# A change to a kernel

A Trainium2 kernel in raw Bass for eight cores. Each change is traced through the code before it is run; then its result is given, and at the end why.

## The inputs

From the reference program:

~~~python
kernel_name = 'mk_prb_d1_jaxref_1024_4d715f'
def setup_inputs(seed: int = 0):
    np.random.seed(seed)
    _w = jnp.asarray
    def _L0_attn_setup():
        import jax, jax.numpy as jnp
        import numpy as np
        NUM_HEADS = 16
        EPS = 1e-05
        key = jax.random.key(seed)
        ks = jax.random.split(key, 9)
        B, S, D = (2, 2048, 1024)
        s = 1.0 / np.sqrt(D)
        return {'x': jax.random.normal(ks[0], (B, S, D), dtype=jnp.float32), 'Wq': jax.random.uniform(ks[1], (D, D), jnp.float32, -s, s), 'bq': jax.random.uniform(ks[2], (D,), jnp.float32, -s, s), 'Wk': jax.random.uniform(ks[3], (D, D), jnp.float32, -s, s), 'bk': jax.random.uniform(ks[4], (D,), jnp.float32, -s, s), 'Wv': jax.random.uniform(ks[5], (D, D), jnp.float32, -s, s), 'bv': jax.random.uniform(ks[6], (D,), jnp.float32, -s, s), 'Wo': jax.random.uniform(ks[7], (D, D), jnp.float32, -s, s), 'bo': jax.random.uniform(ks[8], (D,), jnp.float32, -s, s)}
    _L0_attn_in = _L0_attn_setup()
    def _L0_ffn_setup():
        import jax, jax.numpy as jnp
        import numpy as np
        LN_EPS = 1e-12
        key = jax.random.key(seed)
        ks = jax.random.split(key, 8)
        B, S, H, I, E = (4, 2048, 1024, 4096, 8)
        sH = 1.0 / np.sqrt(H)
        sI = 1.0 / np.sqrt(I)
        return {'hidden_states': jax.random.normal(ks[0], (B, S, H), dtype=jnp.float32), 'Wr': jax.random.uniform(ks[1], (E, H), jnp.float32, -sH, sH), 'W1': jax.random.uniform(ks[2], (E, H, I), jnp.float32, -sH, sH), 'b1': jax.random.uniform(ks[3], (E, I), jnp.float32, -sH, sH), 'Wo': jax.random.uniform(ks[4], (I, H), jnp.float32, -sI, sI), 'bo': jax.random.uniform(ks[5], (H,), jnp.float32, -sI, sI), 'gamma': jnp.ones((H,), jnp.float32), 'beta': jnp.zeros((H,), jnp.float32)}
    _L0_ffn_in = _L0_ffn_setup()
    _d = {
        "L0_attn_x": _L0_attn_in["x"],
        "L0_attn_Wq": _L0_attn_in["Wq"],
        "L0_attn_bq": _L0_attn_in["bq"],
        "L0_attn_Wk": _L0_attn_in["Wk"],
        "L0_attn_bk": _L0_attn_in["bk"],
        "L0_attn_Wv": _L0_attn_in["Wv"],
        "L0_attn_bv": _L0_attn_in["bv"],
        "L0_attn_Wo": _L0_attn_in["Wo"],
        "L0_attn_bo": _L0_attn_in["bo"],
        "L0_ffn_Wr": _L0_ffn_in["Wr"],
        "L0_ffn_W1": _L0_ffn_in["W1"],
        "L0_ffn_b1": _L0_ffn_in["b1"],
        "L0_ffn_Wo": _L0_ffn_in["Wo"],
        "L0_ffn_bo": _L0_ffn_in["bo"],
        "L0_ffn_gamma": _L0_ffn_in["gamma"],
        "L0_ffn_beta": _L0_ffn_in["beta"],
    }
    _x0 = _d["L0_attn_x"]
    _d["L0_attn_x"] = jax.random.normal(jax.random.fold_in(jax.random.key(seed), 1), (4, 4096, 1024), dtype=_x0.dtype)
    del _x0
    return _d
~~~

## The kernel

This version passes the check below. Parts that the changes do not touch are left out, as marked.

~~~python
import numpy as np
import ml_dtypes
from contextlib import ExitStack
import concourse.bass as bass
import concourse.mybir as mybir
from concourse.bass_utils import run_bass_kernel_spmd
F32 = mybir.dt.float32
BF16 = mybir.dt.bfloat16
I32 = mybir.dt.int32
AF = mybir.ActivationFunctionType
ALU = mybir.AluOpType
AX = mybir.AxisListType.X
BF = ml_dtypes.bfloat16
D = 1024
S = 4096
T = 2048
NE = 8
NP = 8
CAP = 288
NSLOT = NE * CAP
NBLK = NSLOT // 128
NPASS = 8
XR = 864
HR = 768
EPS1 = 1e-5
EPS3 = 1e-12
def groups_first():
    out = []
    for k in range(4):
        out.append([("Q", k), ("K", k), ("K", 4 + k), ("V", k), ("NQ", k), ("NK", k),
                    ("V", 4 + k), ("NK", 4 + k)])
    return out
def groups_fill(g):
    out = [("Q", i) for i in range(4)] + [("K", i) for i in range(8)]
    out += [("V", 0)] + [("NQ", i) for i in range(4)] + [("V", 1), ("V", 2)]
    out += [("NK", i) for i in range(4)] + [("V", 3), ("V", 4)]
    out += [("NK", i) for i in range(4, 8)] + [("V", 5), ("V", 6), ("V", 7)]
    if g == 1:
        out.append(("RT", 0))
    return out
def n_units(kind):
    return 8 if kind in ("Q", "K", "V") else 1
def base_of(g):
    return 32 * g + (1 if g >= 2 else 0)
def index_of(g):
    seq = [x for blk in groups_first() for x in blk] if g == 0 else groups_fill(g)
    return {key: base_of(g) + i for i, key in enumerate(seq)}
def fill_plan(g):
    seq = groups_fill(g + 1)
    units = [(key, u) for key in seq for u in range(n_units(key[0]))]
    weight = [6.0 if n % 32 == 0 else 1.0 for n in range(128)]
    total = sum(weight[:126])
    plan, at, acc = [], 0, 0.0
    for n in range(128):
        acc += weight[n] if n < 126 else 0.0
        upto = min(len(units), int(round(acc / total * len(units))))
        plan.append(units[at:upto])
        at = upto
    assert at == len(units)
    return plan
def build():
    nc = bass.Bass("TRN2", target_bir_lowering=False)
    x_h = nc.dram_tensor("xseq", [S, D], F32, kind="ExternalInput").ap()
    wq_h = nc.dram_tensor("wq_c", [NP, 128, 1024], F32, kind="ExternalInput").ap()
    wk_h = nc.dram_tensor("wk_c", [NP, 128, 1024], F32, kind="ExternalInput").ap()
    wv_h = nc.dram_tensor("wv_c", [NP, 128, 1024], F32, kind="ExternalInput").ap()
    wo_h = nc.dram_tensor("wo_c", [128, 8 * 1024], F32, kind="ExternalInput").ap()
    wrt_h = nc.dram_tensor("wrt_c", [128, 64], F32, kind="ExternalInput").ap()
    w1_h = nc.dram_tensor("w1_c", [NE * 16, 128, 2048], F32, kind="ExternalInput").ap()
    wo2_h = nc.dram_tensor("wo2_c", [128, 32 * 1024], F32, kind="ExternalInput").ap()
    bq_h = nc.dram_tensor("bq_t", [128, 8], F32, kind="ExternalInput").ap()
    bk_h = nc.dram_tensor("bk_t", [128, 8], F32, kind="ExternalInput").ap()
    bv_h = nc.dram_tensor("bv_t", [128, 8], F32, kind="ExternalInput").ap()
    b1_h = nc.dram_tensor("b1_t", [128, 32 * 8], F32, kind="ExternalInput").ap()
    bo_h = nc.dram_tensor("bo_b", [128, D], F32, kind="ExternalInput").ap()
    bo2_h = nc.dram_tensor("bo2_b", [128, D], F32, kind="ExternalInput").ap()
    ga_h = nc.dram_tensor("ga_b", [128, D], F32, kind="ExternalInput").ap()
    be_h = nc.dram_tensor("be_b", [128, D], F32, kind="ExternalInput").ap()
    y_h = nc.dram_tensor("y", [T, D], F32, kind="ExternalOutput").ap()
    xn_scr = nc.dram_tensor("xn_scr", [T, D], BF16, kind="Internal").ap()
    xb_scr = nc.dram_tensor("xb_scr", [T, D], F32, kind="Internal").ap()
    res_scr = nc.dram_tensor("res_scr", [T, D], F32, kind="Internal").ap()
    w1bf = nc.dram_tensor("w1bf", [NE * 16, 128, 2048], BF16, kind="Internal").ap()
    perm_g = nc.dram_tensor("perm_g", [NPASS * NSLOT, 1], I32, kind="Internal").ap()
    perm_s = nc.dram_tensor("perm_s", [NPASS * NSLOT, 1], I32, kind="Internal").ap()
# ... lines 86 to 99 left out
    tok_c = nc.inline_tensor((np.arange(16)[None, :] * 128 + np.arange(128)[:, None])
                             .astype(np.int32), name="tok_c").ap()
    ctx = ExitStack()
    with ctx:
        E = ctx.enter_context
        def sb(stack, name, cols, dt):
            return stack.enter_context(nc.sbuf_tensor(name, [128, cols], dt))
# ... lines 107 to 121 left out
        ntb = sb(ctx, "ntb", 1, F32)
        mx = sb(ctx, "mx", 12, F32)
        mq = sb(ctx, "mq", 1, F32)
        mk = sb(ctx, "mk", 1, F32)
        msw = sb(ctx, "msw", 1, F32)
        msi = sb(ctx, "msi", 1, I32)
        negm = [sb(ctx, f"negm{j}", 1, F32) for j in range(2)]
        desti = sb(ctx, "desti", 16, I32)
        tokid = sb(ctx, "tokid", 16, I32)
        npi = sb(ctx, "npi", 1, I32)
        idxg = sb(ctx, "idxg", NBLK, I32)
        idxs = sb(ctx, "idxs", NBLK, I32)
        bos = sb(ctx, "bos", D, F32)
        st_x = ExitStack()
        xnT = sb(st_x, "xnT", 8 * S, BF16)
        st_x.close()
        wo2 = sb(ctx, "wo2", 32 * 1024, BF16)
        st_a = ExitStack()
        O_u = sb(st_a, "O_u", 16 * 1024, BF16)
        wo = sb(st_a, "wo", 8 * 1024, BF16)
        st_a.close()
        st_a = ExitStack()
        xbt = [sb(st_a, f"xbt{j}", D, F32) for j in range(2)]
        bo2s = sb(st_a, "bo2s", D, F32)
        xtf = [sb(st_a, f"xtf{j}", D, F32) for j in range(2)]
        st_a.close()
        st_a = ExitStack()
        xeT = sb(st_a, "xeT", 7168, BF16)
        xe = [sb(st_a, f"xe{j}", D, BF16) for j in range(4)]
# ... lines 151 to 153 left out
        bes = sb(st_a, "bes", D, F32)
        st_a.close()
        E(nc.sbuf_tensor("ow_region", [128, 24 * 1024], BF16))
        st_w = ExitStack()
        stA = sb(st_w, "stA", 512, F32)
        stB = sb(st_w, "stB", 512, F32)
        sums = sb(st_w, "sums", 512, F32)
# ... lines 161 to 178 left out
        fills = sb(st_w, "fills", 144, I32)
        st_w.close()
        w1r = [sb(ctx, f"w1r{j}", 2048, BF16) for j in range(4)]
        st_b = ExitStack()
        KT = [None, None]
        QT = [None, None]
        V = [None, None]
        KT[0] = sb(st_b, "KT0", S, BF16)
        QT[0] = sb(st_b, "QT0", T, BF16)
        V[0] = sb(st_b, "V0", 32 * 192, BF16)
        wqkv = [sb(st_b, f"wqkv{j}", 3072, BF16) for j in range(2)]
        sqq = sb(st_b, "sqq", 2048, BF16)
        st_c = ExitStack()
        KT[1] = sb(st_c, "KT1", S, BF16)
        QT[1] = sb(st_c, "QT1", T, BF16)
        V[1] = sb(st_c, "V1", 32 * 192, BF16)
        P = [sb(st_c, f"P{j}", 1024, BF16) for j in range(4)]
        st_c.close()
        st_c = ExitStack()
        xnf = [sb(st_c, f"xnf{j}", D, F32) for j in range(2)]
        xnb = [sb(st_c, f"xnb{j}", D, BF16) for j in range(2)]
        xt = [sb(st_c, f"xt{j}", D, F32) for j in range(4)]
        st_c.close()
        st_b.close()
        st_b = ExitStack()
        hT = sb(st_b, "hT", 32 * HR, BF16)
        rt = [sb(st_b, f"rt{j}", D, F32) for j in range(4)]
        xr = [sb(st_b, f"xr{j}", D, F32) for j in range(2)]
        st_b.close()
        def ps(stack, name, cols, dt):
            return stack.enter_context(nc.psum_tensor(name, [128, cols], dt))
        pa = ExitStack()
        sc = [ps(pa, f"sc{j}", 1024, F32) for j in range(2)]
        acc = [ps(pa, f"acc{j}", 512, F32) for j in range(2)]
        fb = [ps(pa, f"fb{j}", 512, F32) for j in range(2)]
        pa.close()
        pa = ExitStack()
        tp1 = [ps(pa, f"tp1_{j}", 1024, F32) for j in range(2)]
        pb = ps(pa, "pb", 1024, BF16)
        lgp = ps(pa, "lgp", 512, F32)
        pa.close()
        pa = ExitStack()
        yp = [ps(pa, f"yp{j}", 1024, F32) for j in range(2)]
        zp = [ps(pa, f"zp{j}", 512, F32) for j in range(2)]
        xp = [ps(pa, f"xp{j}", 1024, BF16) for j in range(2)]
        pa.close()
        def sem(name):
            return E(nc.semaphore(name))
        s_cst = sem("s_cst")
        s_bos = sem("s_bos")
        s_ms = sem("s_ms")
        s_xl = [sem(f"s_xl{j}") for j in range(4)]
# ... lines 231 to 236 left out
        s_xp = sem("s_xp")
        s_rt = sem("s_rt")
        s_xb = sem("s_xb")
        s_xns = [sem(f"s_xns{j}") for j in range(2)]
        s_xbs = [sem(f"s_xbs{j}") for j in range(2)]
        s_w = [sem(f"s_w{j}") for j in range(2)]
        s_F = sem("s_F")
        s_E = sem("s_E")
        s_sqr = sem("s_sqr")
        s_ng = sem("s_ng")
        s_S = sem("s_S")
        s_P = sem("s_P")
        s_VA = sem("s_VA")
        s_V = sem("s_V")
        s_cp = sem("s_cp")
        s_O = sem("s_O")
        s_d = sem("s_d")
        s_lg = sem("s_lg")
        s_oh = sem("s_oh")
        s_dst = sem("s_dst")
        s_fl = sem("s_fl")
        s_prm = sem("s_prm")
        s_wo = sem("s_wo")
        s_w1c = [sem(f"s_w1c{j}") for j in range(4)]
        s_wo2 = sem("s_wo2")
# ... lines 262 to 290 left out
        idx = [index_of(g) for g in range(NP)]
        plans = [fill_plan(g) for g in range(NP - 1)]
        n_groups = base_of(NP)
        pos_last = {g: max(idx[g].values()) for g in range(NP)}
        def tok_col(j):
            return j
# ... lines 297 to 304 left out
        def squares_upto(g, key):
            kind, i = key
            if g == 0:
                return 3 * (i % 4) + (1 if kind == "NQ" else 2 if i < 4 else 3)
            return 12 + 3 * (g - 1) + (1 if kind == "NQ" else 2 if i < 4 else 3)
        def square_slot(g, key):
            kind, i = key
            if g == 0:
                return 0 if kind == "NQ" else 1 if i < 4 else 2
            return i % 4
        def blocks_of_step(e):
            lo = (CAP * (e - 1)) // 128 if e >= 1 else 0
            return list(range(lo, CAP * e // 128)) if e >= 1 else []
        def loads_of_step(e):
            if e + 1 >= NE:
                return []
            lo = -(-CAP * (e + 1) // 128)
            return list(range(lo, -(-CAP * (e + 2) // 128)))
        in_order = [("T", b) for b in range(3)]
        for e in range(NE + 1):
            outs = [(b, oc) for b in blocks_of_step(e) for oc in range(32)]
            for ic in range(32):
                if ic % 8 == 4 and ic // 8 >= 1 and ic // 8 - 1 < len(loads_of_step(e)):
                    in_order.append(("T", loads_of_step(e)[ic // 8 - 1]))
                in_order += [("Y", b) for b, oc in outs[ic * len(outs) // 32:(ic + 1) * len(outs) // 32]
                             if oc == 31]
        block = E(nc.Block())
        def sp_ffn_lists(sy, p):
            lo = p * NSLOT
            with nc.allow_non_contiguous_dma(reason="slot lists"):
                sy.dma_start(out=idxg[:, :], in_=perm_g[bass.ds(lo, NSLOT), :].rearrange(
                    "(b p) o -> p (b o)", p=128)).then_inc(f_ix, 16)
                sy.dma_start(out=idxs[:, :], in_=perm_s[bass.ds(lo, NSLOT), :].rearrange(
                    "(b p) o -> p (b o)", p=128)).then_inc(f_ix, 16)
        def sp_ffn_weights(sy):
            for k in range(NE * 16):
                if k >= 4:
                    sy.wait_ge(f_Z, 2 * (k - 4) + 2)
                sy.dma_start(out=w1r[k % 4][:, :], in_=w1bf[k]).then_inc(f_w[k % 4], 16)
        def meet(eng):
            eng.sem_inc(b_in, 1)
            eng.wait_ge(b_go, 1)
            eng.sem_inc(b_out, 1)
        @block.sync
        def _(sy):
            for i in range(32):
                row = (i // 2) * 128 + (T if i % 2 else 0)
                if i >= 4:
                    sy.wait_ge(s_nm, i - 3)
                sy.dma_start(out=xt[i % 4][:, :], in_=x_h[row:row + 128, :]).then_inc(s_xl[i % 4], 16)
            sy.wait_ge(s_prm, 16 * 32)
            sp_ffn_lists(sy, 0)
            sy.wait_ge(s_V, 1024)
            for tt in range(2):
                sy.dma_start(out=xr[tt][:, :], in_=x_h[tt * 128:(tt + 1) * 128, :]).then_inc(s_xr[tt], 16)
            sy.wait_ge(s_O, 32)
            for j in range(4):
                sy.wait_ge(s_w1c[j], 16 * 32)
            for k in range(4):
                sy.dma_start(out=w1r[k][:, :], in_=w1bf[k]).then_inc(f_w[k], 16)
            for tt in range(2, 16):
                sy.wait_ge(s_ox, tt - 1)
                sy.dma_start(out=xr[tt % 2][:, :],
                             in_=x_h[tt * 128:(tt + 1) * 128, :]).then_inc(s_xr[tt % 2], 16)
            sy.wait_ge(s_op, 16)
            sy.dma_start(out=gas[:, :], in_=ga_h[:, :]).then_inc(s_gb, 16)
            sy.dma_start(out=bes[:, :], in_=be_h[:, :]).then_inc(s_gb, 16)
            for k in range(4, NE * 16):
                sy.wait_ge(f_Z, 2 * (k - 4) + 2)
                sy.dma_start(out=w1r[k % 4][:, :], in_=w1bf[k]).then_inc(f_w[k % 4], 16)
            sy.wait_ge(s_dst, 1)
            n = sy.value_load(npi[0:1, 0:1])
            with sy.If(n > 1):
                with sy.Fori(1, n) as p:
                    meet(sy)
                    sp_ffn_lists(sy, p)
                    sp_ffn_weights(sy)
        def gp_gather_xe(ge, b):
            if b >= 4:
                ge.wait_ge(f_T, b - 3)
            ge.indirect_dma_start(
                out=xe[b % 4][:, :], out_offset=None, in_=xn_scr[:, :],
                in_offset=bass.IndirectOffsetOnAxis(idxg[:, b:b + 1], 0)).then_inc(f_g[b % 4], 16)
        def gp_gather_rows(ge, b):
            if b >= 2:
                ge.wait_ge(f_sc[b % 2], 16 * (b // 2))
            ge.indirect_dma_start(
                out=xb[b % 2][:, :], out_offset=None, in_=xb_scr[:, :],
                in_offset=bass.IndirectOffsetOnAxis(idxg[:, b:b + 1], 0)).then_inc(f_xb[b % 2], 16)
            ge.indirect_dma_start(
                out=rb[b % 2][:, :], out_offset=None, in_=res_scr[:, :],
                in_offset=bass.IndirectOffsetOnAxis(idxg[:, b:b + 1], 0)).then_inc(f_rb[b % 2], 16)
        def gp_beta(ge, b):
            ge.wait_ge(f_rb[b % 2], 16 * (b // 2 + 1))
            ge.tensor_tensor(out=rb[b % 2][:, :], in0=rb[b % 2][:, :], in1=bes[:, :],
                             op=ALU.add).then_inc(f_be, 1)
        def gp_scatter(ge, b):
            ge.wait_ge(f_o, b + 1)
            ge.indirect_dma_start(
                out=y_h[:, :], out_offset=bass.IndirectOffsetOnAxis(idxs[:, b:b + 1], 0),
                in_=xb[b % 2][:, :], in_offset=None,
                bounds_check=T - 1, oob_is_err=False).then_inc(f_sc[b % 2], 16)
        def gp_ffn(ge, first):
            nxt = 4
            for b in range(NBLK):
# ... lines 410 to 433 left out
        def _(ge):
            def load_w(g):
                ge.dma_start(out=wqkv[g % 2][:, 0:1024], in_=wq_h[g]).then_inc(s_w[g % 2], 16)
                ge.dma_start(out=wqkv[g % 2][:, 1024:2048], in_=wk_h[g]).then_inc(s_w[g % 2], 16)
                ge.dma_start(out=wqkv[g % 2][:, 2048:3072], in_=wv_h[g]).then_inc(s_w[g % 2], 16)
            load_w(0)
            ge.memset(V[0][:, :].rearrange("p (c s) -> p c s", s=192)[:, :, 64:128], 1.0).then_inc(s_ms, 1)
# ... lines 441 to 461 left out
            def cast_w1(k):
                if k >= 4:
                    ge.wait_ge(s_w1c[k % 4], 16 * (k // 4))
                ge.dma_start(out=w1bf[k], in_=w1_h[k]).then_inc(s_w1c[k % 4], 16)
            done = 0
            for g in range(NP):
                if g + 2 < NP:
                    ge.wait_ge(s_F, pos_last[g] + 1)
                    load_w(g + 2)
                for c in range(16):
                    if c % 4 == 0:
                        ge.wait_ge(s_P, 128 * g + 8 * c + 1)
                    cast_w1(done)
                    done += 1
# ... lines 476 to 483 left out
                if g == 2:
# ... lines 485 to 487 left out
                    ge.dma_start(out=wo[:, :], in_=wo_h[:, :]).then_inc(s_wo, 16)
            ge.wait_ge(s_F, n_groups)
            for c in range(8):
                ge.dma_start(out=wo2[:, c * 4096:(c + 1) * 4096],
# ... lines 492 to 523 left out
        def te_block_in(te, b):
            te.wait_ge(f_g[b % 4], 16 * (b // 4 + 1))
            if b >= 2:
                te.wait_ge(f_X, b - 1)
            for kc in range(8):
                ins = te.transpose(xp[b % 2][:, kc * 128:(kc + 1) * 128],
                                   xe[b % 4][:, kc * 128:(kc + 1) * 128], idb[:, :])
            ins.then_inc(f_T, 1)
        def te_hidden(te, e, ic):
            z = e * 32 + ic
# ... lines 534 to 541 left out
            for kc in range(8):
                ins = te.matmul(zp[z % 2][:, 0:CAP],
                                w1r[k % 4][:, kc * 256 + (ic % 2) * 128:kc * 256 + (ic % 2 + 1) * 128],
                                xeT[:, kc * XR + lo:kc * XR + lo + CAP],
                                start=(kc == 0), stop=(kc == 7))
            ins.then_inc(f_Z, 1)
        def te_out(te, b, ic):
            if ic == 0:
                te.wait_ge(f_G, 32 * (-(-128 * (b + 1) // CAP)))
                if b >= 2:
                    te.wait_ge(f_Ye, b - 1)
            lo = ic * HR + (b * 128) % HR
            for hb in range(2):
                ins = te.matmul(yp[b % 2][:, hb * 512:(hb + 1) * 512], hT[:, lo:lo + 128],
                                wo2[:, ic * 1024 + hb * 512:ic * 1024 + (hb + 1) * 512],
                                start=(ic == 0), stop=(ic == 31))
            if ic == 31:
                ins.then_inc(f_Y, 1)
        def te_ffn(te):
            for e in range(NE):
# ... lines 562 to 573 left out
        def _(te):
            def unit(g, key, u):
                kind, i = key
                f = idx[g][key]
                bank = fb[f % 2]
                w = wqkv[g % 2]
                if u == 0 and f >= 2:
                    te.wait_ge(s_E, f - 1)
                if kind in ("Q", "K"):
                    off = 0 if kind == "Q" else 1024
                    ins = te.matmul(bank[:, :], w[:, off + u * 128:off + (u + 1) * 128],
                                    xnT[:, u * S + i * 512:u * S + (i + 1) * 512],
                                    start=(u == 0), stop=(u == 7))
                elif kind == "V":
                    j = u // 2
                    for kc in range((u % 2) * 4, (u % 2) * 4 + 4):
                        tok = (4 * i + j) * 128
                        ins = te.matmul(bank[:, j * 128:(j + 1) * 128],
                                        xnT[:, kc * S + tok:kc * S + tok + 128],
                                        w[:, 2048 + kc * 128:2048 + (kc + 1) * 128],
                                        start=(kc == 0), stop=(kc == 7))
                elif kind == "RT":
                    te.wait_ge(s_oh, 1)
                    te.matmul(bank[:, 0:128], up[:, :], oh[:, :], start=True, stop=True)
                    ins = te.matmul(bank[:, 128:256], ones[:, :], oh[:, :], start=True, stop=True)
                else:
                    te.wait_ge(s_sqr, squares_upto(g, key))
                    sl = square_slot(g, key)
                    ins = te.matmul(bank[:, :], bones[:, :], sqq[:, sl * 512:(sl + 1) * 512],
                                    start=True, stop=True)
                if u == n_units(kind) - 1:
                    ins.then_inc(s_F, 1)
            te.wait_ge(s_cst, 16 * 15)
            first = groups_first()
            for i in range(36):
                a = i - 1
                if 0 <= a < 32:
# ... lines 611 to 618 left out
                    else:
                        if t >= 1:
                            te.wait_ge(s_xp, t)
                        for kc in range(8):
                            ins = te.transpose(pb[:, kc * 128:(kc + 1) * 128],
                                               xnb[t % 2][:, kc * 128:(kc + 1) * 128], idb[:, :])
                    ins.then_inc(s_tr, 1)
                r = i - 3
                if 0 <= r < 32 and r % 2 == 0:
                    t = r // 2
                    te.wait_ge(s_xf, t + 1)
                    for kc in range(8):
                        ins = te.matmul(lgp[:, t * 8:(t + 1) * 8],
                                        xtf[t % 2][:, kc * 128:(kc + 1) * 128],
                                        wrt[:, kc * 8:(kc + 1) * 8], start=(kc == 0), stop=(kc == 7))
                    ins.then_inc(s_rt, 1)
                if i >= 10:
                    k = (i - 10) // 8
                    if k < 3:
                        todo = first[k][(i - 10) % 8:(i - 10) % 8 + 1]
                        at_first = (i - 10) % 8 == 0
                    else:
                        todo = first[3] if i == 35 else []
                        at_first = i == 35
                    if at_first:
                        te.wait_ge(s_w[0], 48)
                        te.wait_ge(s_xo, 4 * k + 4)
                        te.wait_ge(s_xp, 4 * k + 4)
                    for key in todo:
                        for u in range(n_units(key[0])):
                            unit(0, key, u)
            seen = [0]
            def copied(f):
                if f + 1 > seen[0]:
                    te.wait_ge(s_E, f + 1)
                    seen[0] = f + 1
            def scores(n):
                g, r = divmod(n, 128)
                qt, c = divmod(r, 32)
                copied(idx[g][("Q", qt)])
                copied(idx[g][("K", c // 4)])
                if n >= 2:
                    te.wait_ge(s_P, n - 1)
                for h in range(2):
                    ins = te.matmul(sc[n % 2][:, h * 512:(h + 1) * 512],
                                    KT[g % 2][h * 64:(h + 1) * 64, c * 128:(c + 1) * 128],
                                    QT[g % 2][h * 64:(h + 1) * 64, qt * 512:(qt + 1) * 512],
                                    start=True, stop=True)
                ins.then_inc(s_S, 1)
            te.wait_ge(s_xf, 16)
            te.wait_ge(s_ms, 4)
            scores(0)
            scores(1)
            for n in range(1024):
                g, r = divmod(n, 128)
                c = r % 32
                q = n // 32
                plan = plans[g][r] if g < NP - 1 else []
                early, late = (plan[:4], plan[4:]) if c == 0 else ([], plan)
                if r == 0 and g < NP - 1:
                    te.wait_ge(s_w[(g + 1) % 2], 48 * ((g + 1) // 2 + 1))
                te.wait_ge(s_P, n + 1)
                if n + 2 < 1024:
                    scores(n + 2)
                for key, u in early:
                    unit(g + 1, key, u)
                copied(idx[g][("V", c // 4)])
                if n == 0:
                    te.wait_ge(s_lg, 1)
                if c == 0 and q >= 1:
                    te.wait_ge(s_cp, 2 * q - 1)
                ins = te.matmul(acc[0][:, :], V[g % 2][:, c * 192:c * 192 + 128], P[n % 4][:, 0:512],
                                start=(c == 0), stop=(c == 31))
                if c == 31:
                    ins.then_inc(s_VA, 1)
                if c == 0:
                    for key, u in late[:2]:
                        unit(g + 1, key, u)
                    late = late[2:]
                    if q >= 1:
                        te.wait_ge(s_cp, 2 * q)
                te.matmul(acc[1][:, :], V[g % 2][:, c * 192 + 64:c * 192 + 192], P[n % 4][:, 512:1024],
                          start=(c == 0), stop=(c == 31)).then_inc(s_V, 1)
                for key, u in late:
                    unit(g + 1, key, u)
            te.wait_ge(s_wo, 16)
            te.wait_ge(s_E, n_groups)
            te.wait_ge(s_cp, 64)
            for tt in range(16):
                te.wait_ge(s_O, 29 + tt // 4)
                if tt >= 2:
                    te.wait_ge(s_ob, tt - 1)
                else:
                    te.wait_ge(s_P, 1024)
                for g in range(8):
                    for hb in range(2):
                        ins = te.matmul(yp[tt % 2][:, hb * 512:(hb + 1) * 512],
                                        O_u[:, tt * 1024 + g * 128:tt * 1024 + (g + 1) * 128],
                                        wo[:, g * 1024 + hb * 512:g * 1024 + (hb + 1) * 512],
                                        start=(g == 0), stop=(g == 7))
                ins.then_inc(s_op, 1)
                if tt >= 13:
                    te_block_in(te, tt - 13)
# ... lines 722 to 731 left out
        def se_block_in(se, b):
            se.wait_ge(f_T, b + 1)
            view = xeT[:, 0:8 * XR].rearrange("p (k r) -> p k r", r=XR)
            src = xp[b % 2][:, :].rearrange("p (k r) -> p k r", r=128)
            lo = (b * 128) % XR
            n = min(128, XR - lo)
            if n < 128:
                se.activation(out=view[:, :, 0:128 - n], in_=src[:, :, n:128], func=AF.Copy)
            se.activation(out=view[:, :, lo:lo + n], in_=src[:, :, 0:n], func=AF.Copy).then_inc(f_X, 1)
        def se_gelu(se, e, ic):
            z = e * 32 + ic
            se.wait_ge(f_Z, z + 1)
            lo = (e * CAP) % HR
            n = min(CAP, HR - lo)
            bias = b1s[:, ic * 8 + e:ic * 8 + e + 1]
            if n < CAP:
                se.activation(out=hT[:, ic * HR:ic * HR + CAP - n], in_=zp[z % 2][:, n:CAP],
                              func=AF.Gelu, bias=bias)
            se.activation(out=hT[:, ic * HR + lo:ic * HR + lo + n], in_=zp[z % 2][:, 0:n],
                          func=AF.Gelu, bias=bias).then_inc(f_G, 1)
        def se_ffn(se):
            for e in range(NE):
                ins_b = loads_of_step(e)
                for ic in range(32):
                    se_gelu(se, e, ic)
                    if ic % 8 == 4 and ic // 8 >= 1 and ic // 8 - 1 < len(ins_b):
                        se_block_in(se, ins_b[ic // 8 - 1])
        @block.scalar
        def _(se):
            for dst, src in [(idf, idf_c), (idb, idb_c), (bones, bon_c), (wrt, wrt_h), (b1s, b1_h),
                             (bqs, bq_h), (bks, bk_h), (bvs, bv_h), (bo2s, bo2_h), (up, up_c),
                             (ones, one_c), (w8, w8_c), (ecol, ecol_c), (smask, smask_c),
                             (tokid, tok_c)]:
                se.dma_start(out=dst[:, :], in_=src[:, :]).then_inc(s_cst, 16)
            se.dma_start(out=bos[:, :], in_=bo_h[:, :]).then_inc(s_bos, 16)
            xview = xnT[:, :].rearrange("p (k r) -> p k r", r=S)
            for i in range(35):
                if i < 32:
                    se.wait_ge(s_st, i + 1)
                    if i >= 2:
                        se.wait_ge(s_nm, i - 1)
                    se.activation(out=sd[i % 2][:, :], in_=mv[i % 2][:, 1:2], func=AF.Sqrt,
                                  bias=epsA[:, :]).then_inc(s_sq, 1)
                a = i - 2
                if 0 <= a < 32 and a % 2 == 1:
                    t = a // 2
                    se.wait_ge(s_tr, a + 1)
                    se.activation(out=xview[:, :, T + t * 128:T + (t + 1) * 128],
                                  in_=pb[:, :].rearrange("p (k r) -> p k r", r=128),
                                  func=AF.Copy).then_inc(s_xp, 1)
                a = i - 3
                if 0 <= a < 32 and a % 2 == 0:
                    t = a // 2
                    se.wait_ge(s_xf, t + 1)
                    se.activation(out=xview[:, :, t * 128:(t + 1) * 128],
                                  in_=xtf[t % 2][:, :].rearrange("p (k r) -> p k r", r=128),
                                  func=AF.Copy).then_inc(s_xo, 1)
            se.wait_ge(s_nm, 32)
            for n in range(1024):
                g = n // 128
                if n % 128 == 0:
                    se.wait_ge(s_ng, g + 1)
                if n >= 4:
                    se.wait_ge(s_V, n - 3)
                se.wait_ge(s_S, n + 1)
                se.activation(out=P[n % 4][:, :], in_=sc[n % 2][:, :], func=AF.Exp,
                              bias=negm[g % 2][:, :], scale=0.125).then_inc(s_P, 1)
            def o_apply(tt):
                se.wait_ge(s_or, tt + 1)
                se.activation(out=rt[tt % 4][:, :], in_=rt[tt % 4][:, :], func=AF.Identity,
                              bias=nmr[tt % 2][:, :], scale=rs[tt % 2][:, :]).then_inc(s_oa, 1)
            for tt in range(16):
                se.wait_ge(s_ob, tt + 1)
                se.activation(out=rt[tt % 4][:, :], in_=rt[tt % 4][:, :], func=AF.Relu).then_inc(s_rl, 1)
                if tt >= 1:
                    o_apply(tt - 1)
                se.wait_ge(s_os, tt + 1)
                se.activation(out=sd[tt % 2][:, :], in_=mv[tt % 2][:, 1:2], func=AF.Sqrt,
                              bias=epsA[:, :]).then_inc(s_osq, 1)
                if tt >= 13:
# ... lines 812 to 848 left out
        def _(ve):
            chain = [0]
            def link(ins):
                ins.then_inc(s_d, 1)
                chain[0] += 1
                ve.wait_ge(s_d, chain[0])
            def copy_out(g, key):
                kind, i = key
                f = idx[g][key]
                bank = fb[f % 2]
                ve.wait_ge(s_F, f + 1)
                if kind == "Q":
                    ve.tensor_scalar(out=QT[g % 2][:, i * 512:(i + 1) * 512], in0=bank[:, :],
# ... lines 862 to 872 left out
                else:
                    col = i if kind == "NQ" else 4 + i
                    ve.reduce_max(out=mx[:, col:col + 1], in_=bank[:, :], axis=AX).then_inc(s_E, 1)
            def square(src, lo, hi, slot):
                ve.tensor_tensor(out=sqq[:, slot * 512:slot * 512 + hi - lo], in0=src[:, lo:hi],
                                 in1=src[:, lo:hi], op=ALU.mult).then_inc(s_sqr, 1)
            def bound(g):
                f = max(idx[g][("NK", 7)], idx[g][("NQ", 3)])
                ve.wait_ge(s_E, f + 1)
                ve.reduce_max(out=mq[:, :], in_=mx[:, 0:4], axis=AX)
                link(ve.reduce_max(out=mk[:, :], in_=mx[:, 4:12], axis=AX))
                link(ve.tensor_tensor(out=mq[:, :], in0=mq[:, :], in1=mk[:, :], op=ALU.mult))
                ve.tensor_copy(out=msw[0:64, :], in_=mq[64:128, :])
                link(ve.tensor_copy(out=msw[64:128, :], in_=mq[0:64, :]))
                link(ve.tensor_tensor(out=mq[:, :], in0=mq[:, :], in1=msw[:, :], op=ALU.max))
                link(ve.tensor_scalar(out=msi[:, :], in0=mq[:, :].bitcast(I32), scalar1=0.5,
                                      scalar2=532487669.0, op0=ALU.mult, op1=ALU.add))
                if g >= 2:
                    ve.wait_ge(s_P, 128 * (g - 1))
                ve.tensor_scalar(out=negm[g % 2][:, :], in0=msi[:, :].bitcast(F32), scalar1=-0.13125,
                                 scalar2=None, op0=ALU.mult).then_inc(s_ng, 1)
# ... lines 894 to 896 left out
            def prologue(key):
                kind, i = key
                copy_out(0, key)
                f = idx[0][key]
                if kind in ("Q", "K"):
                    ve.wait_ge(s_E, f + 1)
                    slot = 0 if kind == "Q" else 1 if i < 4 else 2
                    square(QT[0] if kind == "Q" else KT[0], i * 512, (i + 1) * 512, slot)
# ... lines 905 to 942 left out
            ve.wait_ge(s_rt, 16)
            ve.tensor_copy(out=lg[:, :], in_=lgp[:, 0:128]).then_inc(s_lg, 1)
            for key in first[3]:
                prologue(key)
                if key == ("NK", 7):
                    bound(0)
            def choose():
                v3 = lg[:, :].rearrange("p (t e) -> p t e", e=8)
                e3 = eq[:, :].rearrange("p (t e) -> p t e", e=8)
                ve.wait_ge(s_lg, 1)
                link(ve.tensor_reduce(out=lm[:, :], in_=v3, axis=AX, op=ALU.max))
                link(ve.tensor_tensor(out=e3, in0=v3, in1=lm[:, :].unsqueeze(2).to_broadcast([128, 16, 8]),
# ... lines 955 to 961 left out
            def slots():
                f = idx[1][("RT", 0)]
                ve.wait_ge(s_E, f + 1)
                ve.wait_ge(s_oh, 1)
                r3 = rk[:, :].rearrange("p (e t) -> p e t", t=16)
                rv = rk[:, :].rearrange("p (e t) -> p t e", t=16)
                link(ve.tensor_tensor_scan(out=cum[:, :], data0=smask[:, :], data1=pc[:, 128:256],
                                           initial=0.0, op0=ALU.mult, op1=ALU.add))
                link(ve.tensor_tensor(out=rk[:, :], in0=cum[:, :], in1=pc[:, 128:256], op=ALU.subtract))
                link(ve.tensor_tensor(out=rk[:, :], in0=rk[:, :], in1=pc[:, 0:128], op=ALU.add))
                link(ve.tensor_tensor(out=rk[:, :], in0=rk[:, :], in1=oh[:, :], op=ALU.mult))
                link(ve.tensor_reduce(out=rsel[:, :], in_=rv, axis=AX, op=ALU.add))
                o3 = oh[:, :].rearrange("p (e t) -> p e t", t=16)
                link(ve.tensor_tensor(out=r3, in0=o3, in1=ecol[:, :].unsqueeze(2).to_broadcast([128, 8, 16]),
                                      op=ALU.mult))
                link(ve.tensor_reduce(out=dsel[:, :], in_=rv, axis=AX, op=ALU.add))
                link(ve.tensor_tensor(out=dsel[:, :], in0=dsel[:, :], in1=rsel[:, :], op=ALU.add))
                for k in range(1, NPASS):
                    link(ve.tensor_scalar(out=lm[:, :], in0=rsel[:, :], scalar1=float(CAP * k),
                                          scalar2=float(NSLOT - CAP), op0=ALU.is_gt, op1=ALU.mult))
                    link(ve.tensor_tensor(out=dsel[:, :], in0=dsel[:, :], in1=lm[:, :], op=ALU.add))
                link(ve.reduce_max(out=cmx[:, :],
                                   in_=cum[:, :].rearrange("p (e t) -> p e t", t=16)[:, :, 15], axis=AX))
                link(ve.memset(cnp[:, :], 1.0))
                for k in range(1, NPASS):
                    link(ve.scalar_tensor_tensor(out=cnp[:, :], in0=cmx[:, :], scalar=float(CAP * k),
                                                 in1=cnp[:, :], op0=ALU.is_gt, op1=ALU.add))
                link(ve.tensor_copy(out=npi[:, :], in_=cnp[:, :]))
                ve.tensor_copy(out=desti[:, :], in_=dsel[:, :]).then_inc(s_dst, 1)
            def drain(q):
                ve.wait_ge(s_VA, q + 1)
                if q >= 1:
                    ve.wait_ge(s_O, q)
                ve.tensor_copy(out=stA[:, :], in_=acc[0][:, :]).then_inc(s_cp, 1)
                ve.wait_ge(s_V, 32 * (q + 1))
                ve.tensor_copy(out=stB[:, :], in_=acc[1][:, :]).then_inc(s_cp, 1)
            def divide(q, step):
                g, qt = divmod(q, 4)
                if step == 0:
                    ve.wait_ge(s_cp, 2 * q + 2)
                    ve.tensor_copy(out=sums[0:64, :], in_=stA[64:128, :])
                    link(ve.tensor_copy(out=sums[64:128, :], in_=stB[0:64, :]))
                elif step <= 4:
                    lo = (step - 1) * 128
                    link(ve.reciprocal(out=rec[:, lo:lo + 128], in_=sums[:, lo:lo + 128]))
                elif step == 5:
                    ve.tensor_tensor(out=stA[0:64, :], in0=stA[0:64, :], in1=rec[0:64, :], op=ALU.mult)
                    link(ve.tensor_tensor(out=stB[64:128, :], in0=stB[64:128, :], in1=rec[64:128, :],
                                          op=ALU.mult))
                else:
                    view = O_u[:, :].rearrange("p (t g c) -> p t g c", g=8, c=128)
                    ve.tensor_scalar(out=view[0:64, 4 * qt:4 * qt + 4, g, :],
                                     in0=stA[0:64, :].rearrange("p (t c) -> p t c", c=128),
                                     scalar1=bvs[0:64, g:g + 1], scalar2=None, op0=ALU.add)
                    ve.tensor_scalar(out=view[64:128, 4 * qt:4 * qt + 4, g, :],
                                     in0=stB[64:128, :].rearrange("p (t c) -> p t c", c=128),
                                     scalar1=bvs[64:128, g:g + 1], scalar2=None,
                                     op0=ALU.add).then_inc(s_O, 1)
            steps_at = {2: 0, 5: 1, 8: 2, 11: 3, 14: 4, 17: 5, 19: 6}
            for j in range(2):
                ve.wait_ge(s_xns[j], 16 * 8)
                ve.wait_ge(s_xbs[j], 16 * 8)
            ve.wait_ge(s_tr, 32)
            ve.wait_ge(s_xo, 16)
            ve.wait_ge(s_xb, 16)
            choose()
            for n in range(1024):
                g, r = divmod(n, 128)
                c = r % 32
                q = n // 32
                if c == 31:
                    drain(q)
                if q >= 1 and c in steps_at:
                    divide(q - 1, steps_at[c])
                if g < NP - 1:
                    for key in done_at[g].get(r, []):
                        copy_out(g + 1, key)
                        f = idx[g + 1][key]
                        if key == ("K", 7):
                            ve.wait_ge(s_E, f + 1)
                            square(QT[(g + 1) % 2], 0, 2048, 0)
                        if key == ("NQ", 3):
                            square(KT[(g + 1) % 2], 0, 2048, 0)
                        if key == ("NK", 3):
                            square(KT[(g + 1) % 2], 2048, 4096, 0)
                        if key == ("NK", 7):
                            bound(g + 1)
                        if key == ("RT", 0):
                            slots()
            for step in range(7):
                divide(31, step)
            ve.wait_ge(s_bos, 16)
            ve.wait_ge(s_V, 1024)
            def o_scale(tt):
                ve.wait_ge(s_osq, tt + 1)
                link(ve.reciprocal(out=rs[tt % 2][:, :], in_=sd[tt % 2][:, :]))
                ve.scalar_tensor_tensor(out=nmr[tt % 2][:, :], in0=mv[tt % 2][:, 0:1], scalar=-1.0,
                                        in1=rs[tt % 2][:, :], op0=ALU.mult, op1=ALU.mult).then_inc(s_or, 1)
            for tt in range(16):
                ve.wait_ge(s_op, tt + 1)
                if tt >= 4:
                    ve.wait_ge(s_rs[tt % 4], 16 * (tt // 4))
                ve.tensor_tensor(out=rt[tt % 4][:, :], in0=yp[tt % 2][:, :], in1=bos[:, :],
                                 op=ALU.add).then_inc(s_ob, 1)
                if tt >= 1:
# ... lines 1067 to 1080 left out
            with ve.If(n > 1):
                with ve.Fori(1, n) as _p:
# ... lines 1083 to 1085 left out
                    ve_ffn(ve, link)
    return nc
_NC_CACHE = {}
def _get_nc():
    if "nc" not in _NC_CACHE:
        _NC_CACHE["nc"] = build()
    return _NC_CACHE["nc"]
def kernel(L0_attn_x, L0_attn_Wq, L0_attn_bq, L0_attn_Wk, L0_attn_bk,
# ... lines 1094 to 1105 left out
    def qkv_lay(W):
        return np.ascontiguousarray(
            W.reshape(8, 128, 8, 128).transpose(2, 1, 0, 3).reshape(8, 128, 1024))
    def per_partition(b):
        return np.ascontiguousarray(f(b, dtype=np.float32).reshape(8, 128).T)
    def rows(b):
        return np.ascontiguousarray(np.broadcast_to(f(b, dtype=np.float32).reshape(1, D), (128, D)))
    wo_c = np.ascontiguousarray(
# ... lines 1114 to 1146 left out
~~~

## The check

Each version is built for the chip and then run in the instruction-level simulator with its race detector on. The run must end, and the outputs must be finite and agree with the reference within bounds. A version can fail by a data race, a semaphore race, a deadlock, NaN or inf, wrong values, a read of memory that it has not written, or a refusal by the build. The simulator fills memory that was never written with NaN and refuses most reads of bytes that still belong to an earlier tile.

## Change 1, to the kernel above

~~~diff
--- before.py
+++ after.py
@@ -48,12 +48,9 @@
 def fill_plan(g):
     seq = groups_fill(g + 1)
     units = [(key, u) for key in seq for u in range(n_units(key[0]))]
-    weight = [6.0 if n % 32 == 0 else 1.0 for n in range(128)]
-    total = sum(weight[:126])
-    plan, at, acc = [], 0, 0.0
+    plan, at = [], 0
     for n in range(128):
-        acc += weight[n] if n < 126 else 0.0
-        upto = min(len(units), int(round(acc / total * len(units))))
+        upto = (n + 1) // 4 * len(units) // 32 if n % 4 == 3 else at
         plan.append(units[at:upto])
         at = upto
     assert at == len(units)
@@ -246,7 +243,6 @@
         s_ng = sem("s_ng")
         s_S = sem("s_S")
         s_P = sem("s_P")
-        s_VA = sem("s_VA")
         s_V = sem("s_V")
         s_cp = sem("s_cp")
         s_O = sem("s_O")
@@ -669,37 +665,34 @@
             te.wait_ge(s_ms, 4)
             scores(0)
             scores(1)
+            def values(n, rows, h):
+                c = n % 32
+                lo = rows * 64
+                return te.matmul(acc[h][:, :],
+                                 V[(n // 128) % 2][lo:lo + 64, c * 192 + h * 64:c * 192 + h * 64 + 128],
+                                 P[n % 4][lo:lo + 64, h * 512:(h + 1) * 512],
+                                 start=(c == 0 and rows == h), stop=(c == 31 and rows == h))
             for n in range(1024):
                 g, r = divmod(n, 128)
                 c = r % 32
                 q = n // 32
                 plan = plans[g][r] if g < NP - 1 else []
-                early, late = (plan[:4], plan[4:]) if c == 0 else ([], plan)
                 if r == 0 and g < NP - 1:
                     te.wait_ge(s_w[(g + 1) % 2], 48 * ((g + 1) // 2 + 1))
                 te.wait_ge(s_P, n + 1)
-                if n + 2 < 1024:
-                    scores(n + 2)
-                for key, u in early:
-                    unit(g + 1, key, u)
                 copied(idx[g][("V", c // 4)])
                 if n == 0:
                     te.wait_ge(s_lg, 1)
                 if c == 0 and q >= 1:
-                    te.wait_ge(s_cp, 2 * q - 1)
-                ins = te.matmul(acc[0][:, :], V[g % 2][:, c * 192:c * 192 + 128], P[n % 4][:, 0:512],
-                                start=(c == 0), stop=(c == 31))
-                if c == 31:
-                    ins.then_inc(s_VA, 1)
-                if c == 0:
-                    for key, u in late[:2]:
-                        unit(g + 1, key, u)
-                    late = late[2:]
-                    if q >= 1:
-                        te.wait_ge(s_cp, 2 * q)
-                te.matmul(acc[1][:, :], V[g % 2][:, c * 192 + 64:c * 192 + 192], P[n % 4][:, 512:1024],
-                          start=(c == 0), stop=(c == 31)).then_inc(s_V, 1)
-                for key, u in late:
+                    te.wait_ge(s_cp, 2 * q)
+                x = n % 2
+                values(n, 0, x)
+                values(n, 1, 1 - x)
+                if n + 2 < 1024:
+                    scores(n + 2)
+                values(n, 0, 1 - x)
+                values(n, 1, x).then_inc(s_V, 1)
+                for key, u in plan:
                     unit(g + 1, key, u)
             te.wait_ge(s_wo, 16)
             te.wait_ge(s_E, n_groups)
@@ -989,11 +982,10 @@
                 link(ve.tensor_copy(out=npi[:, :], in_=cnp[:, :]))
                 ve.tensor_copy(out=desti[:, :], in_=dsel[:, :]).then_inc(s_dst, 1)
             def drain(q):
-                ve.wait_ge(s_VA, q + 1)
+                ve.wait_ge(s_V, 32 * (q + 1))
                 if q >= 1:
                     ve.wait_ge(s_O, q)
                 ve.tensor_copy(out=stA[:, :], in_=acc[0][:, :]).then_inc(s_cp, 1)
-                ve.wait_ge(s_V, 32 * (q + 1))
                 ve.tensor_copy(out=stB[:, :], in_=acc[1][:, :]).then_inc(s_cp, 1)
             def divide(q, step):
                 g, qt = divmod(q, 4)
~~~

### Trace

1. Hunks in order.
 - `fill_plan`: weights go. Units are dealt only at r % 4 == 3, up to `(n + 1) // 4 * len(units) // 32`. This touches when `fb`, `s_F`, `s_E`, `s_sqr` and `wqkv` are used.
 - `s_VA` is deleted.
 - New `values(n, rows, h)`: a K=64 matmul from half the partitions of `V` and `P` into `acc[h]`, with flags keyed on `rows == h`.
 - Main loop: the two K=128 matmuls become four K=64 ones, `scores(n + 2)` moves between the pairs, the wait is one `s_cp >= 2*q`, and units come last.
 - `drain`: one wait, `s_V >= 32*(q+1)`, before both copies.

2. Does the plan deal every unit? For g+1 >= 2 there are 20 keys of 8 units plus 12 norm units, 172; for g+1 = 1 there is `RT`, 173. At n=3, 172//32 = 5; at n=71, 18*172//32 = 96; at n=127, 32*172//32 = 172. The assert holds, also for 173.

3. Do the squares arrive before the norm units?
 - K7 ends at unit 95, in the batch at r=71. The vector loop there copies it and squares QT. NQ0..2 (units 104 to 106) are in the batch at r=79 and NQ3 (107) at r=83, after which `square(KT...)` follows.
 - NK0..3 (124 to 127) are in the batch at r=95, NK4 (144) at r=107, NK5..7 at r=111.
 - Each `te.wait_ge(s_sqr, ...)` is fed by an earlier vector trip. `bound(g+1)` runs at trip 111, before ScalarE needs `s_ng` at the next group.
 `done_at` is in a part left out; its printed use keys copies to the trip where a plan ends them.

4. Can a batch lock against `drain`? Batch r=95 holds the end of V2, NK0..3 and the first unit of V3, so NK2 waits `s_E` for NK0. The vector engine at trip 95 first does `drain(q)`, needing `s_V = 32*(q+1)`. That increment is on `values(n, 1, x)`, issued before the units, so the copies follow and the batch moves on. At r=127 the last units are V7 (and RT when g=0); `drain` likewise passes first. The next trip's `copied` waits only on copies made by then. `scores(n+2)` at r=126 needs Q0 and K0 of the next group, copied long before. No cycle.

5. Can the later last unit (r=127) meet old data? `load_w(g + 2)` still waits `s_F` at `pos_last[g] + 1`, and KT, QT, V of parity g+1 were last read in group g-1, earlier in the TensorE stream than the unit whose `s_F` permits the copy. Closed by `ve.wait_ge(s_F, f + 1)`.

6. Is each accumulation opened by its first matmul and closed by its last?
 - c=0: n is even, x=0: (rows 0, h 0), (rows 1, h 1), scores, (0,1), (1,0). The start flags fall on (0,0) and (1,1), each the first into its bank.
 - c=31: n is odd, x=1: (0,1), (1,0), scores, (0,0), (1,1). The stop flags fall on the last of each bank.
 - c=7 (n odd): no flags. The two halves of K sum to the old K=128 product.
 Values agree with the old ones when the writes land in order.

7. Are operands legal? V `[0:64 or 64:128, 128 columns]`, P `[same partitions, 512]`, out 128 x 512 fp32: one bank. Both start at 0 or 64. The highest V column is 31*192+64+128 = 6144, exactly its width.

8. Are `P` and `acc` guarded? ScalarE writes `P[n%4]` after `s_V >= n-3`, and `s_V` is now on the fourth matmul of each trip; the Trainium skill's TensorE page states that matmuls complete in program order, so the other three are finished too. `drain(q)` reads both banks after `s_V = 32*(q+1)`; TensorE reopens them after `s_cp >= 2*q`, both copies of block q-1. For q=1 that is 2, which drain(0) supplies. `s_VA` has no printed user left.

9. Now TensorE against itself. Halves rows 0 and rows 1 are different row tiles. The Trainium skill's PSUM page states that different row tiles may not access one PSUM bank at the same time and that software must order them; its TensorE page shows matmuls on separate row groups starting a few ns apart. So program order alone is not separation. Question: for each bank, what lies between a rows-0 write and a rows-1 write?
 - Within a trip, `values(n,1,1-x)` and `values(n,0,1-x)` share `acc[1-x]`. Between them is `scores(n+2)`: its h=0 uses rows 0..63 and its h=1 uses rows 64..127. The h=1 matmul needs the row group held by `values(n,1,1-x)`, and `values(n,0,1-x)` issues behind it. That spacing holds the pair apart.
 - `values(n,0,x)` and `values(n,1,x)` share `acc[x]`: between them `values(n,0,1-x)` reuses rows 0..63, so the first has cleared its row group.
 - Across trips: `values(n,1,x)` then `values(n+1,1,x)`, same row tile. `values(n,0,1-x)` then `values(n+1,0,1-x)`, same row tile. The alternation by `x = n % 2` does this.

10. The last trips: `if n + 2 < 1024: scores(n + 2)` is false at n=1022 and n=1023, and `plan` is `[]` because g = 7.
 - n=1022, x=0: (0,0) to acc[0], (1,1) to acc[1], then directly (0,1) to acc[1], (1,0) to acc[0].
 - (1,1) runs alongside (0,0) on the other row group, starting a little later, so it ends a little later. (0,1) can start as soon as rows 0..63 are free, while (1,1) is still writing acc[1].
 - Same bank, all four quadrants, different row tiles, no wait between. n=1023 repeats it on acc[0]: (1,0) then (0,0).
 No semaphore covers it: `s_V` is on the fourth matmul and nothing on TensorE waits for it there. This is a PSUM bank conflict between unordered writes.

11. Weighing. The fill plan, flags, `drain` and waits close. The open place is step 10, two trips where the separating `scores` drops out. A check that credits no separation by interposed matmuls would object already at n=0; one that follows row tiles objects at n=1022; one that treats all TensorE writes as in order would let the version through. The forecast is a data race on `acc`, with some chance that the detector does not follow row tiles.

Verdict before the run: it fails with a data race (chance of passing: 35 in 100).

### Result

The version failed with a data race.

~~~text
PsumBankConflict: PSUM bank conflict (core 0): PE WRITE(acc1) and the earlier PE WRITE(acc1) both use PSUM bank 5, partitions 0-31, and nothing orders them: the earlier instruction is PE instruction #754 and engine PE is only synchronized with PE instructions through #750. PSUM collision: two Tensor Engine matmuls from different row tiles (stationary operands at SBUF partitions 64 and 0, tiling mode 64x128) write the same PSUM bank quadrant (partitions 0-127 and 0-127) without ordering. The PE array runs different row tiles of one tiling mode concurrently; on trn2 this is NRT error 1004 (PSUM_COLLISION) at 4 or more fp32 columns per matmul and silently wrong sums at 1-2 columns.
Prior Instruction I-2698 :  PE Matmult out=[dt.float32@acc1_set:[[512, 128], [1, 512]]] in=[dt.bfloat16@P0_set+66048:[[1024, 64], [1, 512]], dt.bfloat16@V0_set+393280:[[6144, 64], [1, 128]]] start_tensor_calc=True stop_tensor_calc=False tile_size=(64, 128) tile_position=(64, 0) 
Current Instruction I-2702 :  PE Matmult out=[dt.float32@acc1_set:[[512, 128], [1, 512]]] in=[dt.bfloat16@P0_set+512:[[1024, 64], [1, 512]], dt.bfloat16@V0_set+64:[[6144, 64], [1, 128]]] start_tensor_calc=False stop_tensor_calc=False tile_size=(64, 128) tile_position=(0, 0) 
~~~

## Trying a fix

At n=0, x=0, PE #754 is `values(n, 1, 1 - x)`: P offset 66048 = 64*1024+512, so rows 64..127 into `acc[1]`, bank 5. The current write is `values(n, 0, 1 - x)`, rows 0..63, same bank. The two `scores` matmuls between them are queue order, not completion. The last wait, `s_P >= 1`, counts likely only `scores(0)`, hence "through #750". Step 9 excused this pair; step 10 objected only at n=1022. Splitting K=128 into two row tiles in the four `values` lines set it off; `acc[x]` has the same slip between `values(n, 0, x)` and `values(n, 1, x)`. TensorE must wait for the first pair's completion before the second. One wait in the middle of each trip covers both banks; across trips each bank's newest writer keeps its row tile.

~~~diff
--- before.py
+++ after.py
@@ -245,4 +245,5 @@
         s_P = sem("s_P")
         s_V = sem("s_V")
+        s_VH = sem("s_VH")
         s_cp = sem("s_cp")
         s_O = sem("s_O")
@@ -688,7 +689,8 @@
                 x = n % 2
                 values(n, 0, x)
-                values(n, 1, 1 - x)
+                values(n, 1, 1 - x).then_inc(s_VH, 1)
                 if n + 2 < 1024:
                     scores(n + 2)
+                te.wait_ge(s_VH, n + 1)
                 values(n, 0, 1 - x)
                 values(n, 1, x).then_inc(s_V, 1)
~~~

The increment sits on the second matmul of each trip, and matmuls complete in order, so count n+1 covers the first pair and everything earlier. Both crossings of row tiles follow the wait, in the last two trips too. The producer precedes the wait in the same queue, so no deadlock arises; the new semaphore takes the place of `s_VA`. What remains is a fault in the new fill plan that stopping at n=0 hid, or a check that wants more between trips. Chance of passing: 85 in 100.

The patched version passed the check.

The run confirms that one completion wait per trip satisfies the check; the patched version was not run on a chip. The patch cures the fault and gives up the overlap between a trip's two pairs of matmuls. The K=64 pairs and the fill plan stay. One phrase is false. "Only at n=1022": step 10 also names n=1023.

## Why change 1 failed

The deciding rule is on the Trainium skill's PSUM page and in the message: different row tiles may not access one PSUM bank at once, and software must order them. The kernel before change 1 used all 128 partitions per values matmul, so no two row tiles met in a bank. A chip is exposed: the page measured error 1004 at 4 or more columns, and these writes have 512.

The trace in hindsight. Step 10 named the right mechanism but put it at n=1022 and n=1023; the checker stopped at n=0, on a pair that step 9 had closed.

Step 9: "That spacing holds the pair apart" is false as an ordering: `scores(n+2)` supplies no wait covering the earlier write. Its `acc[x]` closure, "has cleared its row group", is no completion wait either. Step 11's "The open place is step 10, two trips" falls with them: every trip changes the row tile in both banks with no such wait between.

Step 3: "NQ3 (107) at r=83" fails for g=0: with 173 units, 20·173//32 = 108, so it is at r=79. Step 4: "Batch r=95 holds the end of V2" fails there too: 23·173//32 = 124 puts it at r=91.

The result settles step 11's doubt: the detector follows row tiles and credits no interposed matmul. The failing run stopped before n=1022; the patched version, with a wait in every trip, passed to the end. Step 3 leaned on left-out `done_at`, and the pass brought no fault in the fill plan to light.

To carry over. When a K=128 accumulation is split into row tiles of one tiling mode that share a PSUM bank, find a completion wait or an explicit drain between every change of row tile in that bank; matmuls issued in between are neither.
